# A change to a kernel

A Trainium2 kernel in Tile for eight cores. Each change is traced through the code before it is run; then its result is given, and at the end why.

## The inputs

From the reference program:

~~~python
kernel_name = 'mk_macaron_d1_jaxref_r8_69a1c3'
~~~

The reference program's inputs, by name, type and shape, before any split over the cores:

~~~text
L0_attn_x: bfloat16 [4, 1024, 128]
L0_attn_Wq: bfloat16 [128, 128]
L0_attn_bq: bfloat16 [128]
L0_attn_Wk: bfloat16 [128, 128]
L0_attn_bk: bfloat16 [128]
L0_attn_Wv: bfloat16 [128, 128]
L0_attn_bv: bfloat16 [128]
L0_attn_Wq2: bfloat16 [128, 128]
L0_attn_bq2: bfloat16 [128]
L0_attn_Wk2: bfloat16 [128, 128]
L0_attn_bk2: bfloat16 [128]
L0_attn_Wv2: bfloat16 [128, 128]
L0_attn_bv2: bfloat16 [128]
L0_attn_Wo: bfloat16 [128, 128]
L0_attn_bo: bfloat16 [128]
L0_attn_gamma: bfloat16 [128]
L0_attn_beta: bfloat16 [128]
L0_ffn_gate_w: bfloat16 [8, 128]
L0_ffn_w1: bfloat16 [8, 128, 512]
L0_ffn_b1: bfloat16 [8, 512]
L0_ffn_w2: bfloat16 [8, 512, 128]
L0_ffn_b2: bfloat16 [8, 128]
~~~

## The kernel

This version passes the check below.

~~~python
import random
import concourse.bass as bass
import concourse.tile as tile
from concourse import mybir
from concourse.masks import make_identity
FP32 = mybir.dt.float32
BF16 = mybir.dt.bfloat16
ALU = mybir.AluOpType
ACTF = mybir.ActivationFunctionType
AX = mybir.AxisListType
ET = mybir.EngineType
def input_shard_spec():
    return {"L0_attn_x": (None, ("core_a", "core_b", "hbm"), None)}
class Op:
    def __init__(self, eng, us, fn, deps, prio, alloc=None, last=None, ready=0.0):
        self.eng = eng if isinstance(eng, dict) else {eng: us}
        self.fn, self.deps, self.prio = fn, deps, prio
        self.alloc = alloc
        self.last = last
        self.ready = ready
LAT = {"P": 0.20, "A": 0.17, "D": 0.15, "G": 0.17}
T0 = 8.5
TICK = 3.413
FREE = {"P": 11.9 - T0, "A": 10.3 - T0, "D": 10.6 - T0, "G": 17.0 - T0}
def simulate(ops, prio, slots, pen):
    free = dict(FREE)
    slots = {k: [0.0] * n for k, n in slots.items()}
    left = [len(o.deps) for o in ops]
    rt = [o.ready for o in ops]
    ready = [i for i, n in enumerate(left) if n == 0]
    cols = {3: 4000.0}
    st = [0.0] * len(ops)
    on = [""] * len(ops)
    span = 0.0
    while ready:
        best = None
        for i in ready:
            o = ops[i]
            t = rt[i]
            if o.alloc:
                sl = slots[o.alloc]
                if not sl:
                    continue
                t = max(t, sl[0])
            for e, us in o.eng.items():
                s = max(t, free[e])
                key = (s + (pen if e == "D" and us > 0.5 else 0.0), prio[i], s + us)
                if best is None or key < best[0]:
                    best = (key, i, e, us, s)
        if best is None:
            return None
        _, i, e, us, s = best
        ready.remove(i)
        o = ops[i]
        if e == "P":
            w = int((s + T0) // TICK)
            cols[w] = cols.get(w, 0.0) + us / 0.0657 * 128
            if cols.get(w - 1, 0.0) < 3060:
                us *= 1.62
        free[e] = s + us
        end = s + us + LAT[e]
        st[i], on[i] = s, e
        span = max(span, end)
        if o.alloc:
            slots[o.alloc].pop(0)
        for x in o.last or ():
            slots[x.alloc].append(end)
            slots[x.alloc].sort()
        for k, extra in o.users:
            rt[k] = max(rt[k], end + extra)
            left[k] -= 1
            if left[k] == 0:
                ready.append(k)
    return span, st, on
def list_schedule(ops, slots, tries):
    at = {id(o): i for i, o in enumerate(ops)}
    for o in ops:
        o.users = []
    for i, o in enumerate(ops):
        for d, extra in o.deps:
            d.users.append((i, extra))
    rng = random.Random(1)
    base = [o.prio for o in ops]
    cur, pen = list(base), 0.2
    best = simulate(ops, cur, slots, pen)
    for _ in range(tries):
        c, p = list(cur), pen
        if rng.random() < 0.1:
            p = rng.uniform(0.0, 0.4)
        else:
            sigma = rng.choice((0.5, 2, 8, 30))
            for _ in range(rng.choice((1, 3, 10, 40))):
                i = rng.randrange(len(c))
                c[i] = (base if rng.random() < 0.5 else cur)[i] + rng.gauss(0, sigma)
        r = simulate(ops, c, slots, p)
        if r is not None and r[0] <= best[0]:
            cur, pen, best = c, p, r
    _, st, on = best
    return [(ops[i], on[i]) for i in sorted(range(len(ops)), key=lambda i: st[i])]
def kernel(tc, ins, outs):
    nc = tc.nc
    out = outs[0]
    ALLC = [list(range(8))]
    NT = 4
    NE = 8
    MODE = {"f1": ("stt", "stt", "stt", "stt"), "f2": ("stt", "stt", "stt", "stt")}
    with (
        tc.sbuf_pool(name="const", bufs=1) as cp,
        tc.sbuf_pool(name="work", bufs=6) as wp,
        tc.sbuf_pool(name="hid", bufs=24) as hp,
        tc.psum_pool(name="ph", bufs=3) as ph,
        tc.psum_pool(name="po", bufs=2) as po,
        tc.psum_pool(name="pt", bufs=3) as pt,
    ):
        nc.scalar.preload_act_table_set("natural_log_exp_and_others")
        warm = cp.tile([128, 512], BF16, name="warm")
        nc.vector.memset(warm[:], 0.0)
        pwarm = pt.tile([128, 512], FP32, name="pwarm", tag="t")
        for _ in range(6):
            nc.tensor.matmul(pwarm[:], lhsT=warm[:, :128], rhs=warm[:], start=True, stop=True)
        x_sb = cp.tile([128, NT, 128], BF16, name="x_sb")
        xv = ins["L0_attn_x"][:, :, :].rearrange("b p h -> p b h")
        nc.sync.dma_start(out=x_sb[:, 0, :], in_=xv[:, 0, :])
        w1_sb = cp.tile([128, NE, 512], BF16, name="w1_sb")
        w1p = cp.tile([128, NE, 512], BF16, name="w1p")
        w2_sb = cp.tile([128, NE, 4, 128], BF16, name="w2_sb")
        b2_sb = cp.tile([128, 128], BF16, name="b2_sb")
        nc.vector.memset(b2_sb[:], 0.0)
        g_sb = cp.tile([8, 128], BF16, name="g_sb")
        rows = cp.tile([128, 7, 128], BF16, name="rows")
        nc.vector.memset(rows[:], 0.0)
        w1v = ins["L0_ffn_w1"][:, :, :].rearrange("e h f -> h e f")
        w2v = ins["L0_ffn_w2"][:, :, :].rearrange("e (p c) h -> p e c h", c=4)
        for e in range(2):
            nc.sync.dma_start(out=w1_sb[:, e, :], in_=w1v[:, e, :])
        nc.scalar.dma_start(out=g_sb[:], in_=ins["L0_ffn_gate_w"][:, :])
        nc.scalar.dma_start(
            out=w1p[127:128, :, :], in_=ins["L0_ffn_b1"][:, :].unsqueeze(0)
        )
        nc.sync.dma_start(out=x_sb[:, 1:4, :], in_=xv[:, 1:4, :])
        nc.sync.dma_start(out=w2_sb[:, 0:2, :, :], in_=w2v[:, 0:2, :, :])
        nc.sync.dma_start(out=b2_sb[:8, :], in_=ins["L0_ffn_b2"][:, :])
        for s in (slice(2, 4), slice(4, 6), slice(6, 8)):
            nc.sync.dma_start(out=w1_sb[:, s, :], in_=w1v[:, s, :])
            nc.sync.dma_start(out=w2_sb[:, s, :, :], in_=w2v[:, s, :, :])
        wa = {}
        for n in ("Wq", "Wq2", "Wk", "Wk2", "Wv", "Wv2", "Wo"):
            wa[n] = cp.tile([128, 128], BF16, name="a_" + n)
            nc.sync.dma_start(out=wa[n][:], in_=ins["L0_attn_" + n][:, :])
        bcs = {}
        for n in ("gamma", "beta"):
            bcs[n] = cp.tile([128, 128], BF16, name="bc_" + n)
            nc.sync.dma_start(
                out=bcs[n][:], in_=ins["L0_attn_" + n][:].partition_broadcast(128)
            )
        ident = cp.tile([128, 128], BF16, name="ident")
        make_identity(nc, ident[:])
        T = cp.tile([128, 128], BF16, name="T")
        nc.gpsimd.affine_select(
            out=T[:], in_=ident[:], pattern=[[0, 128]], compare_op=ALU.is_gt,
            fill=-1.0, base=127, channel_multiplier=-1,
        )
        nc.gpsimd.memset(T[:, 127:128], 0.0)
        cst = {}
        for i, v in enumerate((1e-5, 1e-3, -1.0)):
            cst[v] = cp.tile([128, 1], FP32, name="cst%d" % i)
            nc.gpsimd.memset(cst[v][:], v)
        neg1 = cst[-1.0]
        xnTs = {}
        def make_xnT(phase):
            t = cp.tile([128, NT, 128], BF16, name="xnT_" + phase)
            (nc.vector if phase == "f1" else nc.gpsimd).memset(t[96:128, :, :], 1.0)
            xnTs[phase] = t
        make_xnT("f1")
        e127 = cp.tile([128, 128], BF16, name="e127")
        nc.gpsimd.memset(e127[:], 0.0)
        nc.gpsimd.memset(e127[:1, 127:128], 1.0)
        make_xnT("at")
        wgp = {}
        for p_ in ("f1", "f2"):
            for t_ in range(NT):
                wgp[p_, t_] = cp.tile([128, 128], BF16, name="wgp_%s%d" % (p_, t_))
                (nc.vector if p_ == "f1" else nc.gpsimd).memset(wgp[p_, t_][:], 0.0)
        make_xnT("f2")
        C = cp.tile([128, 128], BF16, name="C")
        nc.gpsimd.tensor_scalar(
            out=C[:], in0=ident[:], scalar1=-1.0 / 128, scalar2=None, op0=ALU.add
        )
        bmask = cp.tile([128, 16, 8], BF16, name="bmask")
        nc.gpsimd.memset(bmask[:], 1.0)
        nc.gpsimd.affine_select(
            out=bmask[:], in_=bmask[:], pattern=[[-8, 16], [0, 8]],
            compare_op=ALU.is_ge, fill=0.0, base=0, channel_multiplier=1,
        )
        nc.gpsimd.affine_select(
            out=bmask[:], in_=bmask[:], pattern=[[8, 16], [0, 8]],
            compare_op=ALU.is_ge, fill=0.0, base=7, channel_multiplier=-1,
        )
        dsel = cp.tile([128, 8], BF16, name="dsel")
        dself = cp.tile([128, 8], FP32, name="dself")
        nc.vector.reduce_sum(
            dself[:], ident[:].rearrange("p (h d) -> p d h", d=8), axis=AX.X
        )
        nc.gpsimd.tensor_copy(dsel[:], dself[:])
        for i, n in enumerate(("bq", "bk", "bv", "bq2", "bk2", "bv2", "bo")):
            nc.gpsimd.dma_start(out=rows[:1, i, :], in_=ins["L0_attn_" + n][:].unsqueeze(0))
        ops = []
        wgD = {}
        for p_ in ("f1", "f2"):
            for t_ in range(NT):
                wgD[p_, t_] = nc.dram_tensor("wgD_%s%d" % (p_, t_), [NE, 128], BF16)[:, :]
        lane = {"A": nc.scalar, "D": nc.vector, "G": nc.gpsimd}
        def op(eng, us, fn, deps=(), prio=0.0, alloc=None, last=None, ready=0.0):
            deps = [d if isinstance(d, tuple) else (d, 0.0) for d in deps if d is not None]
            o = Op(eng, us, fn, deps, prio, alloc, last, ready)
            ops.append(o)
            return o
        def copy(e, dst, src):
            if e == "A":
                nc.scalar.copy(dst, src)
            else:
                lane[e].tensor_copy(dst, src)
        EV = {"A": 0.158, "D": 0.198}
        EVB = {"A": 0.151, "D": 0.131}
        B = {}
        def sb(key, shape, dt, name, bufs=None):
            kw = {} if bufs is None else {"bufs": bufs}
            B[key] = wp.tile(shape, dt, name=name, **kw)
            return B[key]
        def ps(key, pool, shape, dt, name, tag):
            B[key] = pool.tile(shape, dt, name=name, tag=tag)
            return B[key]
        def norm(src, t, phase, deps, prio, ready=0.0):
            K = (phase, t)
            def f_stats(e):
                nc.vector.bn_stats(out=sb(("st", K), [128, 6], FP32, "st")[:], in_=src[:, t, :])
            def f_aggr(e):
                nc.vector.bn_aggr(out=sb(("mv", K), [128, 2], FP32, "mv")[:], in_=B["st", K][:])
            def f_ln(e):
                nc.scalar.activation(sb(("rs", K), [128, 1], FP32, "rs")[:], B["mv", K][:, 1:2], ACTF.Ln, bias=cst[1e-5][:])
            def f_exp(e):
                nc.scalar.activation(B["rs", K][:], B["rs", K][:], ACTF.Exp, scale=-0.5)
            def f_xn(e):
                nc.vector.tensor_scalar(
                    out=sb(("xn", K), [128, 128], BF16, "xn")[:], in0=src[:, t, :],
                    scalar1=B["mv", K][:, 0:1], scalar2=B["rs", K][:], op0=ALU.subtract, op1=ALU.mult,
                )
            def f_T(e):
                nc.tensor.transpose(ps(("pT", K), pt, [128, 128], BF16, "pT", "t")[:], B["xn", K][:], ident[:])
            def f_copy(e):
                copy(e, xnTs[phase][:127, t, :], B["pT", K][:127, :])
            a = op("D", 0.202, f_stats, deps, prio, ready=ready)
            b = op("D", 0.075, f_aggr, [a], prio)
            c = op("A", 0.188, f_ln, [b], prio)
            d = op("A", 0.094, f_exp, [c], prio)
            x = op("D", 0.223 if phase == "f1" else 0.256, f_xn, [d], prio)
            p = op("P", 0.066, f_T, [x], prio, alloc="t")
            return op(EVB, 0, f_copy, [p], prio, last=[p])
        def gate(phase, t, dep, prio):
            K = ("g" + phase, t)
            def f_lg(e):
                lg = ps(("lg", K), pt, [128, 8], FP32, "lg", "t")
                nc.tensor.matmul(lg[:], lhsT=xnTs[phase][:, t, :], rhs=gT[:], start=True, stop=True)
            def f_nm(e):
                nc.vector.tensor_reduce(out=sb(("nm", K), [128, 1], FP32, "nm")[:], in_=B["lg", K][:], op=ALU.min, axis=AX.X)
            def f_ex(e):
                ex = sb(("ex", K), [128, 8], FP32, "ex")
                zs = sb(("zs", K), [128, 1], FP32, "zs")
                nc.scalar.activation(ex[:], B["lg", K][:], ACTF.Exp, bias=B["nm", K][:], scale=-1.0, accum_out=zs[:])
            def f_mx(e):
                nc.vector.max(out=sb(("mx", K), [128, 8], FP32, "mx")[:], in_=B["ex", K][:])
            def f_rz(e):
                nc.vector.reciprocal(sb(("rz", K), [128, 1], FP32, "rz")[:], B["zs", K][:])
            def f_msk(e):
                nc.vector.scalar_tensor_tensor(
                    out=sb(("msk", K), [128, 8], FP32, "msk")[:], in0=B["ex", K][:], scalar=B["mx", K][:, 1:2],
                    in1=B["ex", K][:], op0=ALU.is_ge, op1=ALU.mult,
                )
            def f_wg(e):
                wg = sb(("wg", phase, t), [128, 8], FP32, "wg_%s%d" % (phase, t), bufs=1)
                nc.vector.tensor_scalar(out=wg[:], in0=B["msk", K][:], scalar1=B["rz", K][:], scalar2=0.5, op0=ALU.mult, op1=ALU.mult)
            def f_wgb(e):
                lane[e].tensor_copy(wgp[phase, t][:, :8], B["wg", phase, t][:])
            def f_pw(e):
                nc.tensor.transpose(ps(("pw", K), pt, [128, 128], BF16, "pwT", "t")[:], wgp[phase, t][:], ident[:])
            def f_wgT(e):
                copy(e, sb(("wgT", K), [128, 128], BF16, "wgT")[:], B["pw", K][:])
            a = op("P", 0.025, f_lg, [dep, gT_ready], prio, alloc="t")
            b = op("D", 0.073, f_nm, [a], prio)
            c = op("A", 0.244, f_ex, [b], prio, last=[a])
            d = op("D", 0.077, f_mx, [c], prio)
            r = op("D", 0.075, f_rz, [c], prio)
            m = op("D", 0.138, f_msk, [d], prio)
            w = op("D", 0.133, f_wg, [m, r], prio)
            v = op({"D": 0.07, "G": 0.13}, 0, f_wgb, [w], prio)
            p = op("P", 0.066, f_pw, [v], prio, alloc="t")
            q = op(EVB, 0, f_wgT, [p], prio, last=[p])
            return w, q
        def scaled(phase, t, xn_op, wgT_op, prio):
            K = (phase, t)
            def f_bc(e):
                src = B["wgT", ("g" + phase, t)][:NE, :]
                wgB = cp.tile([128, NE, 128], BF16, name="wgB_%s%d" % K)
                B["wgB", K] = wgB
                B["xs", K] = cp.tile([128, NE, 128], BF16, name="xs_%s%d" % K)
                nc.sync.dma_start(out=wgD[K], in_=src)
                nc.sync.dma_start(out=wgB[:], in_=wgD[K].partition_broadcast(128))
            bc = op("S", 0.1, f_bc, [wgT_op], prio)
            res = []
            for ex in range(NE):
                def f_xs(e, ex=ex):
                    lane[e].tensor_tensor(
                        out=B["xs", K][:, ex, :], in0=xnTs[phase][:, t, :], in1=B["wgB", K][:, ex, :], op=ALU.mult
                    )
                res.append(op({"G": 0.383, "D": 0.135}, 0, f_xs, [xn_op, (bc, 4.0)], prio + ex))
            return res
        def ffn_s(phase, t, src, acc, dst, xn_op, wg_ops, u0, src_op):
            K = (phase, t)
            xs_ops = scaled(phase, t, xn_op, wg_ops[1], u0 - 8)
            acc_o = []
            def f_pb(e):
                po_t = ps(("oS", K), po, [128, 128], FP32, "p_o", "p_o")
                nc.tensor.matmul(po_t[:], lhsT=B["wgT", ("g" + phase, t)][:], rhs=b2_sb[:], start=True, stop=False)
            first = prev = op("P", 0.066, f_pb, [wg_ops[1]], u0 - 0.5, alloc="o")
            for ex in range(NE):
                u = u0 + ex
                KE = (phase, t, ex)
                def f_up(e, ex=ex, KE=KE):
                    p = ps(("h", KE), ph, [128, 4, 128], FP32, "p_h", "p_h")
                    for c in range(4):
                        nc.tensor.matmul(p[:, c, :], lhsT=w1p[:, ex, c::4], rhs=B["xs", K][:, ex, :], start=True, stop=True)
                def f_relu(e, KE=KE):
                    hT = hp.tile([128, 4, 128], BF16, name="hT")
                    B["hT", KE] = hT
                    if e == "A":
                        nc.scalar.activation(hT[:], B["h", KE][:], ACTF.Relu)
                    else:
                        nc.vector.tensor_scalar_max(hT[:], B["h", KE][:], 0.0)
                def f_down(e, ex=ex, KE=KE):
                    hT = B["hT", KE]
                    for c in range(4):
                        nc.tensor.matmul(
                            B["oS", K][:], lhsT=hT[:, c, :], rhs=w2_sb[:, ex, c, :],
                            start=False, stop=(ex == NE - 1 and c == 3),
                        )
                a = op("P", 0.263, f_up, [xs_ops[ex], w1_ops[ex]], u, alloc="h")
                b = op({"A": 0.478, "D": 0.598}, 0, f_relu, [a], u, last=[a])
                prev = op("P", 0.263, f_down, [b, (prev, -0.2)], u - 1, ready=w_ready[ex][1])
            def f_add(e):
                nc.vector.tensor_tensor(
                    out=(dst if dst is not None else acc[:, t, :]), in0=B["oS", K][:], in1=src[:, t, :], op=ALU.add
                )
            return op("D", 0.202, f_add, [prev, src_op], u0 + NE - 2, last=[first])
        def ffn(phase, t, src, acc, dst, xn_op, wg_ops, u0, src_op, w_ready):
            w_op, wgT_op = wg_ops
            K = (phase, t)
            def f_pb(e):
                pb = ps(("pb", K), pt, [128, 128], FP32, "pb", "t")
                nc.tensor.matmul(pb[:], lhsT=B["wgT", ("g" + phase, t)][:], rhs=b2_sb[:], start=True, stop=True)
            def f_b2(e):
                nc.vector.tensor_tensor(out=acc[:, t, :], in0=B["pb", K][:], in1=acc[:, t, :], op=ALU.add)
            stt = None
            for ex in range(NE):
                u = u0 + ex
                KE = (phase, t, ex)
                def f_up(e, ex=ex, KE=KE):
                    p = ps(("h", KE), ph, [128, 4, 128], FP32, "p_h", "p_h")
                    for c in range(4):
                        nc.tensor.matmul(p[:, c, :], lhsT=w1p[:, ex, c::4], rhs=xnTs[phase][:, t, :], start=True, stop=True)
                def f_relu(e, KE=KE):
                    hT = hp.tile([128, 4, 128], BF16, name="hT")
                    B["hT", KE] = hT
                    if e == "A":
                        nc.scalar.activation(hT[:], B["h", KE][:], ACTF.Relu)
                    else:
                        nc.vector.tensor_scalar_max(hT[:], B["h", KE][:], 0.0)
                def f_down(e, ex=ex, KE=KE):
                    p = ps(("o", KE), po, [128, 128], FP32, "p_o", "p_o")
                    hT = B["hT", KE]
                    for c in range(4):
                        nc.tensor.matmul(p[:], lhsT=hT[:, c, :], rhs=w2_sb[:, ex, c, :], start=(c == 0), stop=(c == 3))
                def f_stt(e, ex=ex, KE=KE):
                    nc.vector.scalar_tensor_tensor(
                        out=(dst if (dst is not None and ex == NE - 1) else acc[:, t, :]),
                        in0=B["o", KE][:], scalar=B["wg", phase, t][:, ex : ex + 1],
                        in1=(src if ex == 0 else acc)[:, t, :], op0=ALU.mult, op1=ALU.add,
                    )
                r1, r2 = w_ready[ex]
                a = op("P", 0.263, f_up, [xn_op, w1_ops[ex]], u, alloc="h")
                b = op({"A": 0.478, "D": 0.598}, 0, f_relu, [a], u, last=[a])
                c = op("P", 0.263, f_down, [b], u - 1, alloc="o", ready=r2)
                stt = op("D", 0.263, f_stt, [c, stt, w_op, src_op], u - 1, last=[c])
                if ex == 4:
                    p = op("P", 0.066, f_pb, [wgT_op], u, alloc="t")
                    stt = op("D", 0.202, f_b2, [p, stt], u, last=[p])
            return stt
        xr = [11.1 - T0] + [13.3 - T0] * 3
        w_ready = [(12.0, 14.0), (12.7, 14.0)] + [(14.75, 15.6)] * 2 + [(16.4, 17.2)] * 2 + [(18.0, 18.8)] * 2
        w_ready = [(r1 - T0, r2 - T0) for r1, r2 in w_ready]
        gT = cp.tile([128, 8], BF16, name="gT")
        gT0 = cp.tile([128, 8], BF16, name="gT0")
        def f_pg(e):
            nc.tensor.transpose(ps("pg", pt, [128, 8], BF16, "pg", "t")[:], g_sb[:], ident[:8, :8])
        def f_gT0(e):
            nc.vector.tensor_copy(gT0[:], B["pg"][:])
        def f_pg2(e):
            nc.tensor.matmul(ps("pg2", pt, [128, 8], FP32, "pg2", "t")[:], lhsT=T[:], rhs=gT0[:], start=True, stop=True)
        def f_gT(e):
            nc.vector.tensor_scalar(out=gT[:], in0=B["pg2"][:], scalar1=-1.0, scalar2=None, op0=ALU.mult)
        a = op("P", 0.03, f_pg, [], -50, alloc="t", ready=11.6 - T0)
        b = op("D", 0.07, f_gT0, [a], -50, last=[a])
        c = op("P", 0.03, f_pg2, [b], -50, alloc="t", ready=11.7 - T0)
        gT_ready = op("D", 0.07, f_gT, [c], -50, last=[c])
        w1_ops = []
        for ex in range(NE):
            def f_prep(e, ex=ex):
                pw = ps(("pw1", ex), ph, [128, 512], FP32, "pw1", "p_h")
                nc.tensor.matmul(pw[:], lhsT=T[:], rhs=w1_sb[:, ex, :], start=True, stop=True)
            def f_prep2(e, ex=ex):
                copy(e, w1p[:127, ex, :], B["pw1", ex][:127, :])
            a = op("P", 0.263, f_prep, [], ex - 2.5, alloc="h", ready=w_ready[ex][0])
            w1_ops.append(op({"A": 0.478, "D": 0.598}, 0, f_prep2, [a], ex - 2.5, last=[a]))
        wf = cp.tile([128, 3, 128], BF16, name="wf")
        Woc = cp.tile([128, 2, 128], BF16, name="Woc")
        R = cp.tile([128, 2, 128], BF16, name="R")
        aw_r = 19.2 - T0
        def f_one(e):
            nc.vector.tensor_scalar(out=rows[:1, 3:5, :], in0=rows[:1, 3:5, :], scalar1=1.0, scalar2=None, op0=ALU.add)
        one_op = op("D", 0.13, f_one, [], 6, ready=aw_r + 0.3)
        wf_ops = []
        for i, n in enumerate(("q", "k", "v")):
            def f1(e, i=i, n=n):
                pw = ps(("wt", i), pt, [128, 128], FP32, "pwt", "t")
                nc.tensor.matmul(pw[:], lhsT=wa["W" + n][:], rhs=T[:], start=True, stop=False)
                nc.tensor.matmul(pw[:], lhsT=rows[:, i, :], rhs=e127[:], start=False, stop=True)
            def f2(e, i=i, n=n):
                copy(e, sb(("wT", i), [128, 128], BF16, "wT")[:], B["wt", i][:])
            def f3(e, i=i, n=n):
                pw2 = ps(("w2", i), pt, [128, 128], FP32, "pw2", "t")
                nc.tensor.matmul(pw2[:], lhsT=B["wT", i][:], rhs=wa["W" + n + "2"][:], start=True, stop=False)
                nc.tensor.matmul(pw2[:], lhsT=e127[:], rhs=rows[:, 3 + i, :], start=False, stop=True)
            def f4(e, i=i, n=n):
                copy(e, wf[:, i, :], B["w2", i][:])
            pr = 6 + i
            a = op("P", 0.13, f1, [], pr, alloc="t", ready=aw_r + 0.4 * i)
            b = op(EV, 0, f2, [a], pr, last=[a])
            c = op("P", 0.131, f3, [b, one_op], pr, alloc="t")
            wf_ops.append(op(EV, 0, f4, [c], pr, last=[c]))
        def f_o1(e):
            nc.tensor.transpose(ps("pwo", pt, [128, 128], BF16, "pwo", "t")[:], wa["Wo"][:], ident[:])
        def f_o2(e):
            copy(e, sb("woT", [128, 128], BF16, "woT", bufs=1)[:], B["pwo"][:])
        def f_r1(e):
            pw = ps("prt", pt, [128, 128], FP32, "pwt", "t")
            nc.tensor.matmul(pw[:], lhsT=ident[:], rhs=T[:], start=True, stop=False)
            nc.tensor.matmul(pw[:], lhsT=rows[:, 6, :], rhs=e127[:], start=False, stop=True)
        def f_r2(e):
            copy(e, sb("RT", [128, 128], BF16, "RT", bufs=1)[:], B["prt"][:])
        a = op("P", 0.066, f_o1, [], 12, alloc="t", ready=aw_r + 1.2)
        woT_op = op(EV, 0, f_o2, [a], 12, last=[a])
        a = op("P", 0.13, f_r1, [], 12, alloc="t", ready=aw_r + 1.2)
        RT_op = op(EV, 0, f_r2, [a], 12, last=[a])
        wo_ops = []
        for nm, dst, d in (("woT", Woc, woT_op), ("RT", R, RT_op)):
            def f1(e, nm=nm):
                pw2 = ps(("pc", nm), pt, [128, 128], FP32, "pw2", "t")
                nc.tensor.matmul(pw2[:], lhsT=B[nm][:], rhs=C[:], start=True, stop=True)
            def f2(e, nm=nm, dst=dst):
                copy(e, dst[:, 0, :], B["pc", nm][:])
            def f3(e, dst=dst):
                nc.gpsimd.tensor_tensor(out=dst[:, 1, :], in0=dst[:, 0, :], in1=bcs["gamma"][:], op=ALU.mult)
            a = op("P", 0.066, f1, [d], 12, alloc="t")
            b = op(EV, 0, f2, [a], 12, last=[a])
            wo_ops.append(op("G", 0.383, f3, [b], 12, ready=aw_r + 2))
        x1 = cp.tile([128, NT, 128], FP32, name="x1")
        x1b = cp.tile([128, NT, 128], FP32, name="x1b")
        x2 = cp.tile([128, NT, 128], FP32, name="x2")
        x3 = cp.tile([128, NT, 128], FP32, name="x3")
        vT = cp.tile([128, NT, 128], BF16, name="vT")
        sS = cp.tile([128, NT, 8], FP32, name="sS")
        sall = cp.tile([128, NT, 8, 8], FP32, name="sall")
        def attn(t, x1_op, prio):
            K = t
            xnT = xnTs["at"][:, t, :]
            def f_x1b(e):
                nc.gpsimd.tensor_tensor(out=x1b[:, t, :], in0=x1[:, t, :], in1=bcs["beta"][:], op=ALU.add)
            def f_qk(e):
                p = ps(("qk", K), pt, [128, 256], FP32, "p_qk", "t")
                nc.tensor.matmul(p[:], lhsT=xnT, rhs=wf[:, 0:2, :].rearrange("p a b -> p (a b)"), start=True, stop=True)
            def f_e1(e):
                nc.scalar.activation(sb(("e1", K), [128, 256], BF16, "e1")[:], B["qk", K][:], ACTF.Exp, bias=neg1[:])
            def f_mm(e):
                nc.vector.scalar_tensor_tensor(
                    out=sb(("qks", K), [128, 256], BF16, "qks")[:], in0=B["e1", K][:], scalar=1.0,
                    in1=B["qk", K][:], op0=ALU.min, op1=ALU.max,
                )
            def f_prod(e):
                q = B["qks", K]
                nc.gpsimd.tensor_tensor(out=sb(("prod", K), [128, 128], FP32, "prod")[:], in0=q[:, :128], in1=q[:, 128:], op=ALU.mult)
            def f_S(e):
                q = B["qks", K]
                nc.tensor.matmul(ps(("S", K), pt, [128, 128], FP32, "pS", "t")[:], lhsT=q[:, 128:], rhs=q[:, :128], start=True, stop=True)
            def f_Sm(e):
                nc.vector.tensor_tensor(
                    out=sb(("Sm", K), [128, 128], BF16, "Sm")[:], in0=B["S", K][:],
                    in1=bmask[:].rearrange("p a b -> p (a b)"), op=ALU.mult,
                )
            def f_pc(e):
                nc.tensor.matmul(ps(("pcs", K), pt, [128, 8], FP32, "pcs", "t")[:], lhsT=B["Sm", K][:], rhs=dsel[:], start=True, stop=True)
            def f_sS(e):
                nc.vector.tensor_copy(sS[:, t, :], B["pcs", K][:])
            def f_send(e):
                inc = cc.remote_dma_broadcast_einops(
                    sall[:, t, :, :], sS[:, t, :], remote_sem=cc.sems[t], repeat="R p f -> S p R f"
                )
                cc.wait_inc(cc.sems[t], inc, acquire=[sall[:, t, :, :]])
            def f_qs(e):
                nc.vector.reduce_sum(sb(("qs", K), [128, 16], FP32, "qs")[:], B["prod", K][:].rearrange("p (h d) -> p h d", d=8), axis=AX.X)
            def f_eps(e):
                nc.vector.tensor_scalar_add(B["qs", K][:], B["qs", K][:], 1e-6)
            def f_rcp(e):
                nc.vector.reciprocal(B["qs", K][:], B["qs", K][:])
            def f_pv(e):
                nc.tensor.matmul(ps(("pv", K), pt, [128, 128], FP32, "p_v", "t")[:], lhsT=xnT, rhs=wf[:, 2, :], start=True, stop=True)
            def f_vb(e):
                nc.vector.tensor_tensor(
                    out=sb(("vb", K), [128, 128], BF16, "vb")[:].rearrange("p (h d) -> p h d", d=8),
                    in0=B["pv", K][:].rearrange("p (h d) -> p h d", d=8),
                    in1=B["qs", K][:].unsqueeze(2).to_broadcast([128, 16, 8]), op=ALU.mult,
                )
            def f_vT(e):
                nc.tensor.transpose(ps(("pvT", K), pt, [128, 128], BF16, "pT", "t")[:], B["vb", K][:], ident[:])
            def f_vTc(e):
                copy(e, vT[:, t, :], B["pvT", K][:])
            xa = norm(x1, t, "at", [x1_op], prio)
            xb = op("G", 0.383, f_x1b, [x1_op], prio + 3, ready=aw_r + 2)
            qk = op("P", 0.131, f_qk, [xa, wf_ops[0], wf_ops[1]], prio, alloc="t")
            e1 = op("A", 0.264, f_e1, [qk], prio)
            mm = op("D", 0.335, f_mm, [e1], prio, last=[qk])
            pr = op("G", 0.383, f_prod, [mm], prio + 1)
            S = op("P", 0.066, f_S, [mm], prio, alloc="t")
            Sm = op("D", 0.202, f_Sm, [S], prio, last=[S])
            pc = op("P", 0.025, f_pc, [Sm], prio, alloc="t")
            sc = op("D", 0.073, f_sS, [pc], prio, last=[pc])
            snd = op("G", 0.1, f_send, [sc], prio)
            qs = op("D", 0.202, f_qs, [pr], prio + 1)
            ep = op("D", 0.077, f_eps, [qs], prio + 1)
            rc = op("D", 0.169, f_rcp, [ep], prio + 1)
            pv = op("P", 0.066, f_pv, [rc, wf_ops[2]], prio + 1, alloc="t")
            vb = op("D", 0.202, f_vb, [pv], prio + 1, last=[pv])
            vt = op("P", 0.066, f_vT, [vb], prio + 1, alloc="t")
            vc = op(EVB, 0, f_vTc, [vt], prio + 1, last=[vt])
            def f_s8(e):
                nc.vector.reduce_sum(sb(("s8", K), [128, 8], FP32, "s8")[:], sall[:, t, :, :].rearrange("p r f -> p f r"), axis=AX.X)
            def f_ST(e):
                nc.gpsimd.tensor_tensor(
                    out=sb(("ST", K), [128, 16, 8], BF16, "ST")[:], in0=bmask[:],
                    in1=B["s8", K][:].unsqueeze(1).to_broadcast([128, 16, 8]), op=ALU.mult,
                )
            def f_pM(e):
                nc.tensor.matmul(
                    ps(("pM", K), pt, [128, 256], FP32, "pM", "t")[:], lhsT=B["ST", K][:].rearrange("p a b -> p (a b)"),
                    rhs=Woc[:].rearrange("p a b -> p (a b)"), start=True, stop=True,
                )
            def f_M(e):
                copy(e, sb(("M", K), [128, 256], BF16, "M")[:], B["pM", K][:])
            def f_py(e):
                py = ps(("py", K), pt, [128, 2, 128], FP32, "py", "t")
                pyf = py[:].rearrange("p a b -> p (a b)")
                nc.tensor.matmul(pyf, lhsT=xnT, rhs=R[:].rearrange("p a b -> p (a b)"), start=True, stop=False)
                nc.tensor.matmul(pyf, lhsT=vT[:, t, :], rhs=B["M", K][:], start=False, stop=True)
            def f_sq(e):
                junk = sb(("junk", K), [128, 128], BF16, "junk")
                ss = sb(("ss", K), [128, 1], FP32, "ss")
                nc.scalar.activation(junk[:], B["py", K][:, 0, :], ACTF.Square, accum_out=ss[:])
            def f_ln(e):
                nc.scalar.activation(sb(("r3", K), [128, 1], FP32, "rs3")[:], B["ss", K][:], ACTF.Ln, bias=cst[1e-3][:], scale=1.0 / 128)
            def f_exp(e):
                nc.scalar.activation(B["r3", K][:], B["r3", K][:], ACTF.Exp, scale=-0.5)
            def f_x2(e):
                nc.vector.scalar_tensor_tensor(
                    out=x2[:, t, :], in0=B["py", K][:, 1, :], scalar=B["r3", K][:], in1=x1b[:, t, :],
                    op0=ALU.mult, op1=ALU.add,
                )
            pb_ = prio + 4
            s8 = op("D", 0.135, f_s8, [(snd, 1.6)], pb_)
            st = op("G", 0.383, f_ST, [s8], pb_)
            pM = op("P", 0.131, f_pM, [st, wo_ops[0]], pb_, alloc="t")
            M = op({"A": 0.264, "D": 0.33}, 0, f_M, [pM], pb_, last=[pM])
            py = op("P", 0.263, f_py, [M, vc, wo_ops[1]], pb_, alloc="t")
            sq = op("A", 0.251, f_sq, [py], pb_)
            ln = op("A", 0.188, f_ln, [sq], pb_)
            ee = op("A", 0.094, f_exp, [ln], pb_)
            x2o = op("D", 0.263, f_x2, [ee, xb], pb_, last=[py])
            xn2 = norm(x2, t, "f2", [x2o], pb_)
            return x2o, xn2, gate("f2", t, xn2, pb_)
        obs = cp.tile([128, NT, 128], BF16, name="obs")
        oall = [cp.tile([64, 8, 2, 128], BF16, name="oall%d" % t) for t in range(NT)]
        outv = out[:, :, :].rearrange("b (r p k) f -> p b r (k f)", r=8, k=2)
        no_wait = [(0.0, 0.0)] * NE
        second = []
        xns = [norm(x_sb, t, "f1", [], 8 * t - 60 if t == 0 else 8 * t - 7, ready=xr[t]) for t in range(NT)]
        gates = [gate("f1", t, xns[t], 8 * t - 40 if t == 0 else 8 * t - 6) for t in range(NT)]
        for t in range(NT):
            if MODE["f1"][t] == "stt":
                x1_op = ffn("f1", t, x_sb, x1, None, xns[t], gates[t], 8 * t, None, w_ready if t == 0 else no_wait)
            else:
                x1_op = ffn_s("f1", t, x_sb, x1, None, xns[t], gates[t], 8 * t, None)
            second.append(attn(t, x1_op, 8 * t - 100))
        for t in range(NT):
            x2o, xn2, g2 = second[t]
            if MODE["f2"][t] == "stt":
                o_op = ffn("f2", t, x2, x3, obs[:, t, :], xn2, g2, 32 + 8 * t, x2o, no_wait)
            else:
                o_op = ffn_s("f2", t, x2, x3, obs[:, t, :], xn2, g2, 32 + 8 * t, x2o)
            def f_out(e, t=t):
                inc = cc.remote_dma_broadcast_einops(
                    oall[t][:], obs[:, t, :], remote_sem=cc.sems[4 + t], repeat="R (p k) f -> S p R k f",
                    sizes={"k": 2},
                )
                cc.wait_inc(cc.sems[4 + t], inc, acquire=[oall[t][:]])
                nc.sync.dma_start(out=outv[:, t, :, :], in_=oall[t][:].rearrange("p r k f -> p r (k f)"))
            op("G", 0.1, f_out, [o_op], 0)
        order = list_schedule(ops, {"h": 3, "o": 2, "t": 3}, 1500)
        with tc.collective(replica_groups=ALLC, shared_outs=[sall[:]] + [o[:] for o in oall], sems=8) as cc:
            with tc.manual_schedule(engines={ET.PE, ET.Activation, ET.DVE, ET.Pool}):
                for o, e in order:
                    o.fn(e)
~~~

## The check

Each version is built for the chip and then run in the instruction-level simulator with its race detector on. The run must end, and the outputs must be finite and agree with the reference within bounds. A version can fail by a data race, a semaphore race, a deadlock, NaN or inf, wrong values, a read of memory that it has not written, or a refusal by the build. The simulator fills memory that was never written with NaN and refuses most reads of bytes that still belong to an earlier tile. Tile gives a tile its slot at its first write; tiles of one tag take their slots in the order in which the code first writes them, while other ready work may be reordered; a deadlock over slots is found when the kernel is built.

## Change 1, to the kernel above

~~~diff
--- before.py
+++ after.py
@@ -18,10 +18,10 @@
         self.alloc = alloc
         self.last = last
         self.ready = ready
-LAT = {"P": 0.20, "A": 0.17, "D": 0.15, "G": 0.17}
+LAT = {"P": 0.20, "A": 0.17, "D": 0.15, "G": 0.17, "S": 0.0}
 T0 = 8.5
 TICK = 3.413
-FREE = {"P": 11.9 - T0, "A": 10.3 - T0, "D": 10.6 - T0, "G": 17.0 - T0}
+FREE = {"P": 11.9 - T0, "A": 10.3 - T0, "D": 10.6 - T0, "G": 17.0 - T0, "S": 20.0 - T0}
 def simulate(ops, prio, slots, pen):
     free = dict(FREE)
     slots = {k: [0.0] * n for k, n in slots.items()}
@@ -103,7 +103,7 @@
     ALLC = [list(range(8))]
     NT = 4
     NE = 8
-    MODE = {"f1": ("stt", "stt", "stt", "stt"), "f2": ("stt", "stt", "stt", "stt")}
+    NSTT = {"f1": (8, 8, 8, 8), "f2": (8, 8, 8, 8)}
     with (
         tc.sbuf_pool(name="const", bufs=1) as cp,
         tc.sbuf_pool(name="work", bufs=6) as wp,
@@ -162,7 +162,7 @@
         )
         nc.gpsimd.memset(T[:, 127:128], 0.0)
         cst = {}
-        for i, v in enumerate((1e-5, 1e-3, -1.0)):
+        for i, v in enumerate((1e-5, -1.0)):
             cst[v] = cp.tile([128, 1], FP32, name="cst%d" % i)
             nc.gpsimd.memset(cst[v][:], v)
         neg1 = cst[-1.0]
@@ -205,10 +205,6 @@
         for i, n in enumerate(("bq", "bk", "bv", "bq2", "bk2", "bv2", "bo")):
             nc.gpsimd.dma_start(out=rows[:1, i, :], in_=ins["L0_attn_" + n][:].unsqueeze(0))
         ops = []
-        wgD = {}
-        for p_ in ("f1", "f2"):
-            for t_ in range(NT):
-                wgD[p_, t_] = nc.dram_tensor("wgD_%s%d" % (p_, t_), [NE, 128], BF16)[:, :]
         lane = {"A": nc.scalar, "D": nc.vector, "G": nc.gpsimd}
         def op(eng, us, fn, deps=(), prio=0.0, alloc=None, last=None, ready=0.0):
             deps = [d if isinstance(d, tuple) else (d, 0.0) for d in deps if d is not None]
@@ -236,6 +232,11 @@
                 nc.vector.bn_stats(out=sb(("st", K), [128, 6], FP32, "st")[:], in_=src[:, t, :])
             def f_aggr(e):
                 nc.vector.bn_aggr(out=sb(("mv", K), [128, 2], FP32, "mv")[:], in_=B["st", K][:])
+            def f_pow(e):
+                nc.gpsimd.tensor_scalar(
+                    out=sb(("rs", K), [128, 1], FP32, "rs")[:], in0=B["mv", K][:, 1:2],
+                    scalar1=1e-5, scalar2=-0.5, op0=ALU.add, op1=ALU.pow,
+                )
             def f_ln(e):
                 nc.scalar.activation(sb(("rs", K), [128, 1], FP32, "rs")[:], B["mv", K][:, 1:2], ACTF.Ln, bias=cst[1e-5][:])
             def f_exp(e):
@@ -251,8 +252,11 @@
                 copy(e, xnTs[phase][:127, t, :], B["pT", K][:127, :])
             a = op("D", 0.202, f_stats, deps, prio, ready=ready)
             b = op("D", 0.075, f_aggr, [a], prio)
-            c = op("A", 0.188, f_ln, [b], prio)
-            d = op("A", 0.094, f_exp, [c], prio)
+            if phase == "f1" and t == 0:
+                c = op("A", 0.188, f_ln, [b], prio)
+                d = op("A", 0.094, f_exp, [c], prio)
+            else:
+                d = op("G", 0.5, f_pow, [b], prio)
             x = op("D", 0.223 if phase == "f1" else 0.256, f_xn, [d], prio)
             p = op("P", 0.066, f_T, [x], prio, alloc="t")
             return op(EVB, 0, f_copy, [p], prio, last=[p])
@@ -296,39 +300,56 @@
             p = op("P", 0.066, f_pw, [v], prio, alloc="t")
             q = op(EVB, 0, f_wgT, [p], prio, last=[p])
             return w, q
-        def scaled(phase, t, xn_op, wgT_op, prio):
+        def scaled(phase, t, experts, xn_op, wgT_op, u0):
             K = (phase, t)
+            first, n = experts[0], len(experts)
             def f_bc(e):
-                src = B["wgT", ("g" + phase, t)][:NE, :]
-                wgB = cp.tile([128, NE, 128], BF16, name="wgB_%s%d" % K)
+                wgB = cp.tile([128, n, 128], BF16, name="wgB_%s%d" % K)
                 B["wgB", K] = wgB
-                B["xs", K] = cp.tile([128, NE, 128], BF16, name="xs_%s%d" % K)
-                nc.sync.dma_start(out=wgD[K], in_=src)
-                nc.sync.dma_start(out=wgB[:], in_=wgD[K].partition_broadcast(128))
-            bc = op("S", 0.1, f_bc, [wgT_op], prio)
-            res = []
-            for ex in range(NE):
-                def f_xs(e, ex=ex):
+                B["xs", K] = cp.tile([128, n, 128], BF16, name="xs_%s%d" % K)
+                wgD = nc.dram_tensor("wgD_%s%d" % K, [n, 128], BF16)[:, :]
+                nc.sync.dma_start(out=wgD, in_=B["wgT", ("g" + phase, t)][first:NE, :])
+                nc.sync.dma_start(out=wgB[:], in_=wgD.partition_broadcast(128))
+            bc = op("S", 0.1, f_bc, [wgT_op], u0)
+            res = {}
+            for ex in experts:
+                def f_xs(e, k=ex - first):
                     lane[e].tensor_tensor(
-                        out=B["xs", K][:, ex, :], in0=xnTs[phase][:, t, :], in1=B["wgB", K][:, ex, :], op=ALU.mult
+                        out=B["xs", K][:, k, :], in0=xnTs[phase][:, t, :], in1=B["wgB", K][:, k, :], op=ALU.mult
                     )
-                res.append(op({"G": 0.383, "D": 0.135}, 0, f_xs, [xn_op, (bc, 4.0)], prio + ex))
+                res[ex] = op("G", 0.383, f_xs, [xn_op, (bc, 4.6)], u0 + ex)
             return res
-        def ffn_s(phase, t, src, acc, dst, xn_op, wg_ops, u0, src_op):
+        def ffn(phase, t, src, acc, dst, xn_op, wg_ops, u0, src_op, w_ready):
+            w_op, wgT_op = wg_ops
             K = (phase, t)
-            xs_ops = scaled(phase, t, xn_op, wg_ops[1], u0 - 8)
-            acc_o = []
+            ns = NSTT[phase][t]
+            late = range(ns, NE)
+            xs_ops = scaled(phase, t, late, xn_op, wgT_op, u0) if late else {}
             def f_pb(e):
-                po_t = ps(("oS", K), po, [128, 128], FP32, "p_o", "p_o")
-                nc.tensor.matmul(po_t[:], lhsT=B["wgT", ("g" + phase, t)][:], rhs=b2_sb[:], start=True, stop=False)
-            first = prev = op("P", 0.066, f_pb, [wg_ops[1]], u0 - 0.5, alloc="o")
+                if late:
+                    pb = ps(("oS", K), po, [128, 128], FP32, "p_o", "p_o")
+                else:
+                    pb = ps(("oS", K), pt, [128, 128], FP32, "pb", "t")
+                nc.tensor.matmul(
+                    pb[:], lhsT=B["wgT", ("g" + phase, t)][:], rhs=b2_sb[:], start=True, stop=not late
+                )
+            def f_add(e):
+                last = dst is not None and late
+                nc.vector.tensor_tensor(
+                    out=(dst if last else acc[:, t, :]), in0=B["oS", K][:],
+                    in1=(acc if ns else src)[:, t, :], op=ALU.add,
+                )
+            stt = down = None
+            if late:
+                pb_op = down = op("P", 0.066, f_pb, [wgT_op, xs_ops[ns]], u0 + ns, alloc="o")
             for ex in range(NE):
                 u = u0 + ex
                 KE = (phase, t, ex)
                 def f_up(e, ex=ex, KE=KE):
                     p = ps(("h", KE), ph, [128, 4, 128], FP32, "p_h", "p_h")
+                    rhs = xnTs[phase][:, t, :] if ex < ns else B["xs", K][:, ex - ns, :]
                     for c in range(4):
-                        nc.tensor.matmul(p[:, c, :], lhsT=w1p[:, ex, c::4], rhs=B["xs", K][:, ex, :], start=True, stop=True)
+                        nc.tensor.matmul(p[:, c, :], lhsT=w1p[:, ex, c::4], rhs=rhs, start=True, stop=True)
                 def f_relu(e, KE=KE):
                     hT = hp.tile([128, 4, 128], BF16, name="hT")
                     B["hT", KE] = hT
@@ -337,48 +358,16 @@
                     else:
                         nc.vector.tensor_scalar_max(hT[:], B["h", KE][:], 0.0)
                 def f_down(e, ex=ex, KE=KE):
+                    if ex < ns:
+                        p = ps(("o", KE), po, [128, 128], FP32, "p_o", "p_o")
+                    else:
+                        p = B["oS", K]
                     hT = B["hT", KE]
                     for c in range(4):
                         nc.tensor.matmul(
-                            B["oS", K][:], lhsT=hT[:, c, :], rhs=w2_sb[:, ex, c, :],
-                            start=False, stop=(ex == NE - 1 and c == 3),
+                            p[:], lhsT=hT[:, c, :], rhs=w2_sb[:, ex, c, :],
+                            start=(ex < ns and c == 0), stop=(c == 3 and (ex < ns or ex == NE - 1)),
                         )
-                a = op("P", 0.263, f_up, [xs_ops[ex], w1_ops[ex]], u, alloc="h")
-                b = op({"A": 0.478, "D": 0.598}, 0, f_relu, [a], u, last=[a])
-                prev = op("P", 0.263, f_down, [b, (prev, -0.2)], u - 1, ready=w_ready[ex][1])
-            def f_add(e):
-                nc.vector.tensor_tensor(
-                    out=(dst if dst is not None else acc[:, t, :]), in0=B["oS", K][:], in1=src[:, t, :], op=ALU.add
-                )
-            return op("D", 0.202, f_add, [prev, src_op], u0 + NE - 2, last=[first])
-        def ffn(phase, t, src, acc, dst, xn_op, wg_ops, u0, src_op, w_ready):
-            w_op, wgT_op = wg_ops
-            K = (phase, t)
-            def f_pb(e):
-                pb = ps(("pb", K), pt, [128, 128], FP32, "pb", "t")
-                nc.tensor.matmul(pb[:], lhsT=B["wgT", ("g" + phase, t)][:], rhs=b2_sb[:], start=True, stop=True)
-            def f_b2(e):
-                nc.vector.tensor_tensor(out=acc[:, t, :], in0=B["pb", K][:], in1=acc[:, t, :], op=ALU.add)
-            stt = None
-            for ex in range(NE):
-                u = u0 + ex
-                KE = (phase, t, ex)
-                def f_up(e, ex=ex, KE=KE):
-                    p = ps(("h", KE), ph, [128, 4, 128], FP32, "p_h", "p_h")
-                    for c in range(4):
-                        nc.tensor.matmul(p[:, c, :], lhsT=w1p[:, ex, c::4], rhs=xnTs[phase][:, t, :], start=True, stop=True)
-                def f_relu(e, KE=KE):
-                    hT = hp.tile([128, 4, 128], BF16, name="hT")
-                    B["hT", KE] = hT
-                    if e == "A":
-                        nc.scalar.activation(hT[:], B["h", KE][:], ACTF.Relu)
-                    else:
-                        nc.vector.tensor_scalar_max(hT[:], B["h", KE][:], 0.0)
-                def f_down(e, ex=ex, KE=KE):
-                    p = ps(("o", KE), po, [128, 128], FP32, "p_o", "p_o")
-                    hT = B["hT", KE]
-                    for c in range(4):
-                        nc.tensor.matmul(p[:], lhsT=hT[:, c, :], rhs=w2_sb[:, ex, c, :], start=(c == 0), stop=(c == 3))
                 def f_stt(e, ex=ex, KE=KE):
                     nc.vector.scalar_tensor_tensor(
                         out=(dst if (dst is not None and ex == NE - 1) else acc[:, t, :]),
@@ -386,13 +375,18 @@
                         in1=(src if ex == 0 else acc)[:, t, :], op0=ALU.mult, op1=ALU.add,
                     )
                 r1, r2 = w_ready[ex]
-                a = op("P", 0.263, f_up, [xn_op, w1_ops[ex]], u, alloc="h")
+                a = op("P", 0.263, f_up, [xn_op, w1_ops[ex], xs_ops.get(ex)], u, alloc="h")
                 b = op({"A": 0.478, "D": 0.598}, 0, f_relu, [a], u, last=[a])
-                c = op("P", 0.263, f_down, [b], u - 1, alloc="o", ready=r2)
-                stt = op("D", 0.263, f_stt, [c, stt, w_op, src_op], u - 1, last=[c])
-                if ex == 4:
+                if ex < ns:
+                    c = op("P", 0.263, f_down, [b], u - 1, alloc="o", ready=r2)
+                    stt = op("D", 0.263, f_stt, [c, stt, w_op, src_op], u - 1, last=[c])
+                else:
+                    down = op("P", 0.263, f_down, [b, (down, -LAT["P"])], u - 1, ready=r2)
+                if ex == 4 and not late:
                     p = op("P", 0.066, f_pb, [wgT_op], u, alloc="t")
-                    stt = op("D", 0.202, f_b2, [p, stt], u, last=[p])
+                    stt = op("D", 0.202, f_add, [p, stt], u, last=[p])
+            if late:
+                stt = op("D", 0.202, f_add, [down, stt, src_op], u0 + NE - 2, last=[pb_op])
             return stt
         xr = [11.1 - T0] + [13.3 - T0] * 3
         w_ready = [(12.0, 14.0), (12.7, 14.0)] + [(14.75, 15.6)] * 2 + [(16.4, 17.2)] * 2 + [(18.0, 18.8)] * 2
@@ -572,11 +566,12 @@
             def f_sq(e):
                 junk = sb(("junk", K), [128, 128], BF16, "junk")
                 ss = sb(("ss", K), [128, 1], FP32, "ss")
-                nc.scalar.activation(junk[:], B["py", K][:, 0, :], ACTF.Square, accum_out=ss[:])
-            def f_ln(e):
-                nc.scalar.activation(sb(("r3", K), [128, 1], FP32, "rs3")[:], B["ss", K][:], ACTF.Ln, bias=cst[1e-3][:], scale=1.0 / 128)
-            def f_exp(e):
-                nc.scalar.activation(B["r3", K][:], B["r3", K][:], ACTF.Exp, scale=-0.5)
+                nc.scalar.activation(junk[:], B["py", K][:, 0, :], ACTF.Square, scale=128.0**-0.5, accum_out=ss[:])
+            def f_pow(e):
+                nc.gpsimd.tensor_scalar(
+                    out=sb(("r3", K), [128, 1], FP32, "rs3")[:], in0=B["ss", K][:],
+                    scalar1=1e-3, scalar2=-0.5, op0=ALU.add, op1=ALU.pow,
+                )
             def f_x2(e):
                 nc.vector.scalar_tensor_tensor(
                     out=x2[:, t, :], in0=B["py", K][:, 1, :], scalar=B["r3", K][:], in1=x1b[:, t, :],
@@ -589,30 +584,22 @@
             M = op({"A": 0.264, "D": 0.33}, 0, f_M, [pM], pb_, last=[pM])
             py = op("P", 0.263, f_py, [M, vc, wo_ops[1]], pb_, alloc="t")
             sq = op("A", 0.251, f_sq, [py], pb_)
-            ln = op("A", 0.188, f_ln, [sq], pb_)
-            ee = op("A", 0.094, f_exp, [ln], pb_)
+            ee = op("G", 0.5, f_pow, [sq], pb_)
             x2o = op("D", 0.263, f_x2, [ee, xb], pb_, last=[py])
             xn2 = norm(x2, t, "f2", [x2o], pb_)
-            return x2o, xn2, gate("f2", t, xn2, pb_)
+            return x2o, xn2, gate("f2", t, xn2, pb_ if NSTT["f2"][t] < NE else 30 + 8 * t)
         obs = cp.tile([128, NT, 128], BF16, name="obs")
         oall = [cp.tile([64, 8, 2, 128], BF16, name="oall%d" % t) for t in range(NT)]
         outv = out[:, :, :].rearrange("b (r p k) f -> p b r (k f)", r=8, k=2)
-        no_wait = [(0.0, 0.0)] * NE
         second = []
         xns = [norm(x_sb, t, "f1", [], 8 * t - 60 if t == 0 else 8 * t - 7, ready=xr[t]) for t in range(NT)]
-        gates = [gate("f1", t, xns[t], 8 * t - 40 if t == 0 else 8 * t - 6) for t in range(NT)]
+        gates = [gate("f1", t, xns[t], 8 * t - (40 if t == 0 else 6 if NSTT["f1"][t] == NE else 18)) for t in range(NT)]
         for t in range(NT):
-            if MODE["f1"][t] == "stt":
-                x1_op = ffn("f1", t, x_sb, x1, None, xns[t], gates[t], 8 * t, None, w_ready if t == 0 else no_wait)
-            else:
-                x1_op = ffn_s("f1", t, x_sb, x1, None, xns[t], gates[t], 8 * t, None)
+            x1_op = ffn("f1", t, x_sb, x1, None, xns[t], gates[t], 8 * t, None, w_ready)
             second.append(attn(t, x1_op, 8 * t - 100))
         for t in range(NT):
             x2o, xn2, g2 = second[t]
-            if MODE["f2"][t] == "stt":
-                o_op = ffn("f2", t, x2, x3, obs[:, t, :], xn2, g2, 32 + 8 * t, x2o, no_wait)
-            else:
-                o_op = ffn_s("f2", t, x2, x3, obs[:, t, :], xn2, g2, 32 + 8 * t, x2o)
+            o_op = ffn("f2", t, x2, x3, obs[:, t, :], xn2, g2, 32 + 8 * t, x2o, w_ready)
             def f_out(e, t=t):
                 inc = cc.remote_dma_broadcast_einops(
                     oall[t][:], obs[:, t, :], remote_sem=cc.sems[4 + t], repeat="R (p k) f -> S p R k f",
~~~

### Trace

1. Hunks in order.
 - `LAT`/`FREE`: a key "S" is added, host-side only.
 - `MODE` becomes `NSTT`, all entries 8.
 - `cst`: the 1e-3 column goes; two `[128,1]` tiles remain.
 - The `wgD` DRAM tensors move into `scaled`.
 - `norm`: a Pool `f_pow` replaces Ln and Exp except for phase f1, t=0; it touches tags `mv` and `rs`.
 - `scaled`, `ffn_s` and `ffn` merge; these touch PSUM tags `p_h`, `p_o`, `t` and the tags `hT`, `wgB`, `xs`.
 - Attention: `f_sq` gains a scale, and Pool `f_pow` replaces Ln/Exp on `ss`, `rs3`.
 - The f2 gate priority changes; `no_wait` goes and every FFN gets `w_ready`.

2. Which branches are live? `ns = NSTT[phase][t]` is 8 for all eight calls, so `late = range(8, 8)`, which is empty and falsy. `xs_ops` is `{}`, and `scaled` never runs. No `wgB`, `xs` or DRAM scratch is made, and no op names engine "S". `xs_ops.get(ex)` returns None, which `op` drops with `if d is not None`.

3. The merged `ffn`, first trip ex=0: `rhs = xnTs[phase][:, t, :]` since 0 < 8. `f_down` takes a new `p_o` tile, with `start=(ex < ns and c == 0)` true only at c=0 and `stop` true only at c=3. That is one accumulation group per tile, as in the old code. At ex=0 `f_stt` reads `src`, and from then on `acc`. At ex=7 its output goes to `dst` when one exists.

4. Trip ex=4: `if ex == 4 and not late` schedules `f_pb` with alloc "t". In `f_pb` the else arm makes `ps(("oS", K), pt, ..., "pb", "t")`, and `stop=not late` is True with `start=True`. `f_add` reads `B["oS", K]`, the key just written. Does it write `dst` too early for f2? `last = dst is not None and late` yields the empty range for f2 and False for f1; both are falsy, so the output is `acc[:, t, :]`. Its `in1=(acc if ns else src)` is `acc`. This equals the removed `f_b2`, and ex=5 follows through `stt`. The final `if late:` is skipped and `stt` from ex=7 returns.

5. Could closures bind the wrong values? `ns`, `late`, `K` and `xs_ops` are locals of one `ffn` call, while `ex` and `KE` are bound as defaults. Each deferred function sees its own call's values.

6. Names: `cst[1e-5]` is still read by the f1 t=0 `f_ln`, and `neg1 = cst[-1.0]` exists. The only reader of `cst[1e-3]` was the attention `f_ln`, now deleted. `no_wait`, `MODE` and `ffn_s` have no surviving readers. `w_ready` is defined before the loops that pass it.

7. `f_pow` in `norm`: `in0=B["mv", K][:, 1:2]` is the fp32 variance written by `bn_aggr`; the output is a new `rs` `[128,1]` tile in SBUF. Pool touches no PSUM here, which the Trainium skill's PSUM page forbids. The value is (var + 1e-5)^-0.5, the same as Exp(-0.5·Ln(var + 1e-5)), and the base is positive. `f_xn` reads `B["rs", K]`, written under that key on either arm. Is `ALU.pow` legal in a Pool `tensor_scalar`? The Trainium skill does not say; `ALU.pow` is an arithmetic operation on fp32 and no printed line refuses it. This stays as residual risk.

8. Attention: Square with `scale=128.0**-0.5` gives y²/128 per element, so `ss` becomes the mean square. The skill's ScalarE page gives `func(scale * in + bias)`, so the scale is applied before squaring. Then (ss + 1e-3)^-0.5 matches the old Ln with `scale=1.0 / 128` and bias 1e-3. `f_x2` reads `B["r3", K]`, written by `f_pow`. `py` is held by alloc until x2o's `last=[py]`, after both of its readers.

9. The removed ScalarE instructions carried waits from `bn_aggr` and to `f_xn`. Are they replaced? `mv` and `rs` are Tile tiles with tracked accesses, so the D-to-Pool and Pool-to-D waits are generated. `f_pow` reads no bytes from another Pool instruction, so the unsynchronised Q7 cores do not matter.

10. Pool order: `f_send` and its `wait_inc` sit in the same stream as `f_pow`. Could a core wait for a peer whose send lies behind that wait? The seed is `random.Random(1)`, so all cores hold one order. Each send precedes its own wait, and what feeds send t starts earlier in the simulated order. No cycle across cores follows.

11. PSUM slots: can `simulate` return None on the base priorities, so that `best[0]` fails? Slots are h=3, o=2, t=3. Only `pb` holds a t slot while awaiting h and o work: its release waits for stt ex=4. The f2 gate priority moved from `pb_` = 8t−96 to 30+8t, because `NSTT < NE` is false. So f2 downs can hold both o slots while awaiting `w_op`, which needs a t slot for `lg`.

12. Closing that: a lock needs three `pb` tiles unfinished at once, all waiting for o, while f2 t=0 holds both o slots before its gate's `lg`. A `pb` needs its own gate finished, so these would be f1 t=1, 2, 3. By then f2 t=0 has crossed attention: Pool work free only from 8.5, a remote lag of 1.6 and more than twenty serial ops, several microseconds. Meanwhile f1 t=1 needs about 0.53 of PE per expert, and its downs have priority 7 to 14 against 31 upward. By ex=4 it should have released its `pb`. The exact schedule cannot be run by hand, so this is unlikely rather than excluded. Searched candidates that lock are dropped by `if r is not None`.

13. Does `w_ready` on every FFN harm anything? It delays a down to at most 18.8−8.5 = 10.3 in the model, monotone in ex. It blocks no build-time slot. hT live tiles are limited: ups need h slots and the two relu lanes, about 0.27 per tile together, while the eight preps use the same lanes; early experts' downs free slots before 10.3. Passing 24 with an earlier tile's release behind is not indicated.

14. SBUF work tags, 6 slots: `rs`, `mv`, `st`, `xn` have 12 users, and a seventh needs the last reader of one of the first six already ordered. The four f1 norms depend only on input, later ones on x1 and x2 rows, so the first is long finished. `wgT` has 8 users; the seventh is an f2 tile, by which time f1 t=0's `pb` is done. `junk`, `ss`, `rs3` have four users each. SBUF use falls slightly.

15. Weighing: the live arithmetic is the old arithmetic with the rsqrt moved to Pool. The riskiest new access is Pool `f_pow` on `mv`/`ss`; it is SBUF fp32, and the writer precedes it through `[b]` or `[sq]` and Tile's tracking. Remaining doubts are pow being accepted on Pool and a slot lock in the scheduler. The forecast is a pass.

Verdict before the run: it passes the check (chance of passing: 85 in 100).

### Result

The version was refused by the build.

~~~text
AssertionError: tensor_scalar on nc.gpsimd: op0=add and op1=pow must each be one of bypass, add, subtract, mult, max, min, is_equal, is_gt, is_ge, is_le, is_lt, the Pool engine's TENSOR_SCALAR op set (neuron-cc: NCC_IXCG966 "Instruction engine check failed (Pool)"; a bit-vector op pair is a Vector-engine-only form there, NCC_IBIR766). not_equal and the bit-vector ops run on nc.vector.tensor_scalar; divide, pow, mod and abs_max on neither engine's tensor_scalar
~~~

## Trying a fix

The message refuses `tensor_scalar` on `nc.gpsimd` with `op0=add` and `op1=pow`: `pow` is outside Pool's printed op set, and neither engine's `tensor_scalar` takes it. Step 7 leaves that legality open. The change adds two such calls, both named `f_pow`: in `norm` on `mv`, for every tile but phase f1, t=0, and in `attn` on `ss`. The message fits either, and names neither. It comes when the ordered ops emit their instructions, after `list_schedule`. Moving the call to `nc.vector` would meet the same refusal. This repair supplies (v + eps)^-0.5 by a route already built: ScalarE Ln, then Exp with scale -0.5, at both places. In `attn`, `scale=128.0**-0.5` already makes `ss` the mean, so Ln takes no 1/128, but needs its 1e-3 bias tile back.

~~~diff
--- before.py
+++ after.py
@@ -163,5 +163,5 @@
         nc.gpsimd.memset(T[:, 127:128], 0.0)
         cst = {}
-        for i, v in enumerate((1e-5, -1.0)):
+        for i, v in enumerate((1e-5, 1e-3, -1.0)):
             cst[v] = cp.tile([128, 1], FP32, name="cst%d" % i)
             nc.gpsimd.memset(cst[v][:], v)
@@ -233,9 +233,4 @@
             def f_aggr(e):
                 nc.vector.bn_aggr(out=sb(("mv", K), [128, 2], FP32, "mv")[:], in_=B["st", K][:])
-            def f_pow(e):
-                nc.gpsimd.tensor_scalar(
-                    out=sb(("rs", K), [128, 1], FP32, "rs")[:], in0=B["mv", K][:, 1:2],
-                    scalar1=1e-5, scalar2=-0.5, op0=ALU.add, op1=ALU.pow,
-                )
             def f_ln(e):
                 nc.scalar.activation(sb(("rs", K), [128, 1], FP32, "rs")[:], B["mv", K][:, 1:2], ACTF.Ln, bias=cst[1e-5][:])
@@ -253,9 +248,6 @@
             a = op("D", 0.202, f_stats, deps, prio, ready=ready)
             b = op("D", 0.075, f_aggr, [a], prio)
-            if phase == "f1" and t == 0:
-                c = op("A", 0.188, f_ln, [b], prio)
-                d = op("A", 0.094, f_exp, [c], prio)
-            else:
-                d = op("G", 0.5, f_pow, [b], prio)
+            c = op("A", 0.188, f_ln, [b], prio)
+            d = op("A", 0.094, f_exp, [c], prio)
             x = op("D", 0.223 if phase == "f1" else 0.256, f_xn, [d], prio)
             p = op("P", 0.066, f_T, [x], prio, alloc="t")
@@ -568,9 +560,8 @@
                 ss = sb(("ss", K), [128, 1], FP32, "ss")
                 nc.scalar.activation(junk[:], B["py", K][:, 0, :], ACTF.Square, scale=128.0**-0.5, accum_out=ss[:])
-            def f_pow(e):
-                nc.gpsimd.tensor_scalar(
-                    out=sb(("r3", K), [128, 1], FP32, "rs3")[:], in0=B["ss", K][:],
-                    scalar1=1e-3, scalar2=-0.5, op0=ALU.add, op1=ALU.pow,
-                )
+            def f_ln(e):
+                nc.scalar.activation(sb(("r3", K), [128, 1], FP32, "rs3")[:], B["ss", K][:], ACTF.Ln, bias=cst[1e-3][:])
+            def f_exp(e):
+                nc.scalar.activation(B["r3", K][:], B["r3", K][:], ACTF.Exp, scale=-0.5)
             def f_x2(e):
                 nc.vector.scalar_tensor_tensor(
@@ -585,5 +576,6 @@
             py = op("P", 0.263, f_py, [M, vc, wo_ops[1]], pb_, alloc="t")
             sq = op("A", 0.251, f_sq, [py], pb_)
-            ee = op("G", 0.5, f_pow, [sq], pb_)
+            ln = op("A", 0.188, f_ln, [sq], pb_)
+            ee = op("A", 0.094, f_exp, [ln], pb_)
             x2o = op("D", 0.263, f_x2, [ee, xb], pb_, last=[py])
             xn2 = norm(x2, t, "f2", [x2o], pb_)
~~~

No `pow` is left, and Ln and Exp appear in forms the passing kernel already built. The value is unchanged: the mean square plus 1e-3, to the power -0.5. SBUF grows back by one `[128, 1]` tile. The simulated order differs from both earlier versions, and the f2 gates keep priority 30 + 8t, so a lock between the three `t` and two `o` slots remains possible. It needs three unfinished `pb` tiles at once, which looks unlikely. Chance of passing: 90 in 100.

The patched version passed the check.

The run confirms that the version with no `pow` builds and passes; it was not run on a chip. The patch cures the fault at both places, and no other printed `tensor_scalar` uses `pow`. It gives up one part of the change, the move of the inverse square root to Pool, and keeps the merged `ffn`. The arm for `late` experts stays untested, since every `NSTT` entry is 8.

## Why change 1 failed

The rule that decides comes from the build's message: each op of a Pool `tensor_scalar` must be in that engine's set. `add` is in it, so the second op alone is at fault. The first call met is one in `norm`, since attention's `f_pow` depends through `xa` on `norm` with phase "at". Before the change ScalarE's Ln and Exp did this work, so the set was never asked about `pow`.

On a chip. The build refuses this version, so no program exists and nothing reaches a chip.

The trace in hindsight. Step 7 went wrong, and step 8 repeated the omission for attention by checking only the formula. Step 7 asked the right question, "Is `ALU.pow` legal in a Pool `tensor_scalar`?", and answered "`ALU.pow` is an arithmetic operation on fp32 and no printed line refuses it". It kept the point as residual risk, but let the step pass on the absence of a rule. Being arithmetic does not put an op in an engine's set.

The printed kernel gave a warning: its only Pool `tensor_scalar`, which builds `C`, uses only `op0=ALU.add`, and no line used `pow` anywhere. A new combination of op, engine and instruction form was unproved, and should have weighed far more than the 15 in 100 that the forecast left for failure.

Step 14 says the tag `rs` has 12 users and stays safe; the count holds. Step 12 only called the slot lock unlikely, and its claim that a lock needs three unfinished `pb` tiles is too narrow: downs of two later experts of one tile can hold both `o` slots while the `stt` chain waits for an earlier expert's down, which then finds no slot. The patched version keeps the f2 gate priorities and meets no lock in its own order; as its ops have other engines and costs, that does not prove the order of the failing version.

Two smaller slips did not touch the result. Step 10 treats `cc.wait_inc` as a wait in the Pool stream; as called here it only declares the count to come and holds no engine, and this core's later accesses to the `acquire` buffer wait. Step 1 says that `scaled` merged with the other two functions; only `ffn_s` went into `ffn`, while `scaled` remains a function of its own.

To carry over. When a change moves a computation to another engine, check each ALU op against the set that this engine accepts in this instruction form; `pow` is refused in `tensor_scalar` on Pool and Vector, and an op that no passing line uses in that form is unproved.
